# A change to a kernel

A Trainium2 kernel in raw Bass. Each change is traced through the code before it is run; then its result is given, and at the end why.

## The inputs

From the reference program:

~~~python
kernel_name = 'mk_flamingo_gated_d4_seqx_r8_8bc4fb'
~~~

The reference program's inputs, by name, type and shape:

~~~text
x: float32 [16, 128, 256]
ctx_2048: float32 [16, 128, 256]
g_xattn: float32 [4]
g_ffn: float32 [4]
L0_xattn_ssm_kernel: float32 [16, 256]
L0_xattn_D: float32 [16]
L0_ffn_router_w: float32 [64, 256]
L0_ffn_gate_up_proj: float32 [64, 128, 256]
L0_ffn_down_proj: float32 [64, 256, 64]
L0_ffn_shared_gate_w: float32 [64, 256]
L0_ffn_shared_up_w: float32 [64, 256]
L0_ffn_shared_down_w: float32 [256, 64]
L0_ffn_shared_expert_gate_w: float32 [1, 256]
L1_xattn_Wq: float32 [256, 256]
L1_xattn_Wk: float32 [256, 256]
L1_xattn_Wv: float32 [256, 256]
L1_ffn_router_w: float32 [256, 8]
L1_ffn_w1: float32 [8, 256, 1024]
L1_ffn_w2: float32 [8, 512, 256]
L1_ffn_w_gate: float32 [256, 1024]
L1_ffn_w_up: float32 [256, 1024]
L1_ffn_w_down: float32 [1024, 256]
L2_xattn_Wq: float32 [256, 256]
L2_xattn_bq: float32 [256]
L2_xattn_Wkv: float32 [256, 512]
L2_xattn_bkv: float32 [512]
L2_xattn_Wp: float32 [256, 256]
L2_xattn_bp: float32 [256]
L2_ffn_W1: float32 [1024, 256]
L2_ffn_b1: float32 [1024]
L2_ffn_W2: float32 [256, 1024]
L2_ffn_b2: float32 [256]
L2_ffn_s_act1: float32 [1]
L2_ffn_s_act2: float32 [1]
L3_ffn_w1: float32 [1024, 256]
L3_ffn_w2: float32 [256, 1024]
~~~

## The kernel

This version passes the check below. Parts that the changes do not touch are left out, as marked.

~~~python
from contextlib import ExitStack, contextmanager
import numpy as np
import concourse.bass as bass
from concourse import mybir
F32 = mybir.dt.float32
F16 = mybir.dt.float16
BF16 = mybir.dt.bfloat16
ALU = mybir.AluOpType
ACT = mybir.ActivationFunctionType
AXX = mybir.AxisListType.X
P = 128
NB = 16
D = 256
KT = D // P
T = NB * P
# ... lines 16 to 19 left out
    sh = Shared()
    def sb(n, shape, dt=F32):
        return ctx.enter_context(nc.sbuf_tensor(n, shape, dt))
    sh.X = sb("X", [P, NB, D])
    sh.H = sb("H", [P, NB, D])
    sh.gates = sb("gates", [P, 8])
    graw = sb("graw", [P, 8])
    sh.eps = sb("eps", [P, 1])
    sh.ident = sb("ident", [P, P])
    sh.ident16 = sb("ident16", [P, P], BF16)
    sh.identh = sb("identh", [P, P], F16)
# ... lines 31 to 35 left out
        def _(sp):
            sp.dma_start(graw[:, 0:4], g_xattn.partition_broadcast(P)).then_inc(s_load, 16)
            sp.dma_start(graw[:, 4:8], g_ffn.partition_broadcast(P)).then_inc(s_load, 16)
        @block.gpsimd
        def _(pool):
            nc.gpsimd.memset(sh.eps[:, :], EPS).then_inc(s_set, 1)
            nc.gpsimd.memset(sh.ident[:, :], 0.0).then_inc(s_set, 1)
            pool.wait_ge(s_set, 2)
            nc.gpsimd.affine_select(out=sh.ident[:, :], in_=sh.ident[:, :], compare_op=ALU.not_equal, fill=1.0,
                                    base=0, pattern=[[-1, P]], channel_multiplier=1).then_inc(s_ident, 1)
        @block.vector
        def _(dve):
            dve.wait_ge(s_ident, 1)
            nc.vector.tensor_copy(sh.ident16[:, :], sh.ident[:, :])
            nc.vector.tensor_copy(sh.identh[:, :], sh.ident[:, :])
    sh.graw = graw
# ... lines 52 to 58 left out
        self.nc, self.sh = nc, sh
# ... lines 60 to 92 left out
    def whole(self, eng):
        eng.wait_ge(self.s_norm, NB)
def long_convolution(nc, sh, x, ctx_flip, ctxT_flip, ssm_pad, ssm_D):
    NH, HD = 16, 8
# ... lines 97 to 102 left out
    Q = 4
# ... lines 104 to 109 left out
        def sb(n, shape, dt=F32):
            return ctx.enter_context(nc.sbuf_tensor("conv_" + n, shape, dt))
        def sem(n):
            return nc.alloc_semaphore(name="conv_" + n)
# ... lines 114 to 130 left out
        gate = sh.gates[:, 0:1]
        S = ctx.enter_context(nc.psum_tensor("conv_S", [P, NS, HG, 512], F32))
        Y = ctx.enter_context(nc.psum_tensor("conv_Y", [P, 2, 512], F32))
# ... lines 134 to 141 left out
        def scaled(k):
            g = k % NG
            h = g % 2 * CG + g // 2
            return toep[:, h:h + NP * 2 + 1:NP * 2, :]
# ... lines 146 to 237 left out
                def low(c):
                    pool.wait_ge(s_khi, c + 1)
                    nc.gpsimd.tensor_tensor(parts[:, 3, quarter(c), :], kf[:, quarter(c), :], parts[:, 2, quarter(c), :],
                                            ALU.subtract).then_inc(s_klo, 1)
# ... lines 242 to 268 left out
                def low(c):
                    dve.wait_ge(s_qhi, c + 1)
                    nc.vector.tensor_tensor(parts[:, 1, quarter(c), :], sh.H[:, quarter(c), :], parts[:, 0, quarter(c), :],
                                            ALU.subtract).then_inc(s_qlo, 1)
# ... lines 273 to 277 left out
                def output(b):
                    dve.wait_ge(s_Y, (b + 1) * NP)
                    nc.vector.scalar_tensor_tensor(out=sh.X[:, b, :], in0=Y[:, b % 2, 0:D], scalar=gate,
                                                   in1=sh.X[:, b, :], op0=ALU.mult, op1=ALU.add).then_inc(s_res, 1)
# ... lines 282 to 350 left out
    PAIRS = NB // 2
    def __init__(self, nc, ctx, sh, name, norm=None):
        self.nc, self.sh, self.norm = nc, sh, norm
        self.s_hi, self.s_lo, self.s_T, self.s_even, self.s_odd = (
            nc.alloc_semaphore(name=f"{name}_{n}") for n in ("hi", "lo", "T", "even", "odd"))
        self.parts = ctx.enter_context(nc.sbuf_tensor(name + "_parts", [P, 2, 2, 2, D], F16))
        self.TP = ctx.enter_context(nc.psum_tensor(name + "_TP", [P, 2, 2, 8 * P], F16))
# ... lines 358 to 366 left out
    def target(self, p, par):
        return self.sh.hT[:, :, :, bass.ds((p * 2 + par) * P, P)]
    def transposes(self, slot, par):
        return self.TP[:, slot, par, 0:2 * KT * P].rearrange("p (a k c) -> p a k c", a=2, k=KT)
    def vector(self, dve):
        nc, sh = self.nc, self.sh
# ... lines 373 to 388 left out
        nc, sh = self.nc, self.sh
# ... lines 390 to 420 left out
    def whole(self, eng):
        eng.wait_ge(self.s_even, self.PAIRS + 2)
        eng.wait_ge(self.s_odd, self.PAIRS + 2)
class NormTransposed:
    Q = 4
    QUARTERS = NB // Q
    PAIRS = NB // 2
    BANKS = 4
    def __init__(self, nc, ctx, sh, name):
        self.nc, self.sh = nc, sh
        self.s_stats, self.s_mv, self.s_std, self.s_rstd, self.s_shift, self.s_norm, self.s_T, self.s_hi, self.s_lo = (
            nc.alloc_semaphore(name=f"{name}_{x}") for x in ("stats", "mv", "std", "rstd", "shift", "norm", "T", "hi", "lo"))
# ... lines 433 to 435 left out
        self.TP = ctx.enter_context(nc.psum_tensor(name + "_TP", [P, self.BANKS, 2, KT, P], F32))
    def quarter(self, c):
        return slice(c * self.Q, (c + 1) * self.Q)
    def target(self, part, p):
        return self.sh.hT[:, part, :, p * 2 * P:(p + 1) * 2 * P].rearrange("p k (t c) -> p k t c", t=2)
    def turned(self, p):
        return self.TP[:, p % self.BANKS, :, :, :].rearrange("p t k c -> p k t c")
    def vector(self, dve):
        nc, sh = self.nc, self.sh
# ... lines 445 to 457 left out
        def low(p):
            dve.wait_ge(self.s_hi, p + 1)
            nc.vector.tensor_tensor(self.target(1, p), self.turned(p), self.target(0, p), ALU.subtract).then_inc(self.s_lo, 1)
# ... lines 461 to 471 left out
        nc, sh = self.nc, self.sh
# ... lines 473 to 510 left out
    def whole(self, eng):
        eng.wait_ge(self.s_lo, self.PAIRS)
# ... lines 513 to 515 left out
        def _(sp):
            for step in steps:
                step.sync(sp)
        @block.scalar
        def _(act):
            for step in steps:
                step.scalar(act)
        @block.vector
        def _(dve):
            for step in steps:
                step.vector(dve)
        @block.tensor
        def _(pe):
            for step in steps:
                step.tensor(pe)
PRODUCTS = ((0, 0), (0, 1), (1, 0))
# ... lines 532 to 540 left out
        self.nc, self.sh, self.m, self.w = nc, sh, m, w
        self.n = m.tiles // m.chunk
        self.s_load = [nc.alloc_semaphore(name=f"{name}_load{i}") for i in range(self.n)]
        self.s_hi, self.s_lo = (nc.alloc_semaphore(name=f"{name}_{x}") for x in ("hi", "lo"))
        sh.W = ctx.enter_context(nc.sbuf_tensor(name, [P, m.tiles + 2 * m.chunk, 2, TW], F16))
# ... lines 546 to 572 left out
TAKEN = -3.0e38
# ... lines 574 to 578 left out
        def sb(n, shape, dt=F32):
            return ctx.enter_context(nc.sbuf_tensor(f"{name}_{n}", shape, dt))
        def sem(n):
            return nc.alloc_semaphore(name=f"{name}_{n}")
# ... lines 583 to 592 left out
        inv = sb("inv", [P, NB])
# ... lines 594 to 599 left out
        s_load, s_hi, s_lo, s_L, s_d, s_e, s_comb, s_CT, s_ct, s_out, s_Lc = map(sem, (
            "load", "hi", "lo", "L", "chain", "exp", "comb", "CT", "ct", "out", "Lc"))
        with nc.Block() as block:
            @block.sync
            def _(sp):
                sp.dma_start(rw[:, :, :], router).then_inc(s_load, 16)
                load.sync(sp)
                load.landed(sp)
                sp.wait_ge(s_ct, 1)
                sp.dma_start(weights_T, combT[:, :]).then_inc(s_out, 16)
                sp.wait_ge(s_out, 16)
# ... lines 611 to 681 left out
def experts(nc, sh, m, load, weights_T, gate, name):
# ... lines 683 to 686 left out
    with ExitStack() as ctx:
        def sb(n, shape, dt=F32):
            return ctx.enter_context(nc.sbuf_tensor(f"{name}_{n}", shape, dt))
# ... lines 690 to 698 left out
        U = ctx.enter_context(nc.psum_tensor(name + "_U", [P, 2, CT], F32))
        O = ctx.enter_context(nc.psum_tensor(name + "_O", [P, CT // P, D], F32))
        s_wb, s_G, s_U, s_sg, s_t1, s_a, s_hi, s_lo, s_O = map(sems2, ("wb", "G", "U", "sg", "t1", "a", "hi", "lo", "O"))
        s_res = nc.alloc_semaphore(name=name + "_res")
        s_zero = nc.alloc_semaphore(name=name + "_zero")
# ... lines 704 to 723 left out
            def _(sp):
                def step(c, f, u, n):
                    sp.wait_ge(s_t1[u], n + 1)
                    for half in range(2):
                        src = weights_T[bass.ds(f * 2 + half, 1), bass.ds(c * CT, CT)].to_broadcast([P // 2, CT])
                        sp.dma_start(wb[half * 64:half * 64 + 64, u, :], src).then_inc(s_wb[u], 16)
                with sp.Fori(0, NC) as c:
                    steps(sp, c, lambda f, u, n: step(c, f, u, n))
# ... lines 732 to 771 left out
                def output(c):
                    u = (NF - 1) % 2
                    dve.wait_ge(s_O[u], (c + 1) * uses[u] + 1)
                    xs = sh.X[:, bass.ds(c * (CT // P), CT // P), :]
                    nc.vector.scalar_tensor_tensor(out=xs, in0=O[:, :, :], scalar=gate, in1=xs, op0=ALU.mult,
                                                   op1=ALU.add).then_inc(s_res, 1)
# ... lines 778 to 828 left out
class LoadSplit:
    def __init__(self, nc, ctx, items, name):
        self.nc, self.items = nc, items
        self.s_load = [nc.alloc_semaphore(name=f"{name}_load{i}") for i in range(len(items))]
        self.s_hi = nc.alloc_semaphore(name=name + "_hi")
        self.stages = [ctx.enter_context(nc.sbuf_tensor(f"{name}_stage{i}", [P, src.shape[1]], F32)) for i, (_, src) in enumerate(items)]
    def sync(self, sp):
        for s_load, stage, (_, src) in zip(self.s_load, self.stages, self.items):
            sp.dma_start(stage[:, :], src).then_inc(s_load, 16)
    def scalar(self, act):
        for s_load, stage, (dst, _) in zip(self.s_load, self.stages, self.items):
# ... lines 840 to 842 left out
        for i, (stage, (dst, _)) in enumerate(zip(self.stages, self.items)):
# ... lines 844 to 847 left out
def rms_attention(nc, sh, ctxT, weights, gate, clear):
    NH, HD = 32, 8
# ... lines 850 to 852 left out
    HALF = NG // 2
    NR = 4
# ... lines 855 to 857 left out
    RING = 3
    with ExitStack() as ctx:
        def sb(n, shape, dt=F32, where=ctx):
            return where.enter_context(nc.sbuf_tensor("rms_" + n, shape, dt))
        def sem(n):
            return nc.alloc_semaphore(name="rms_" + n)
# ... lines 864 to 869 left out
        s_n, s_hi, s_lo, s_vx, s_zero = map(sem, ("n", "hi", "lo", "vx", "zero"))
# ... lines 871 to 900 left out
                    def _(sp):
                        sp.dma_start(fq[:, :, :].rearrange("p k n -> p (k n)"), weights["q"]).then_inc(s_fq, 16)
                        sp.dma_start(fkv[:, :, :].rearrange("p k n -> p (k n)"), weights["kv"]).then_inc(s_fkv, 16)
                        src = ctxT.rearrange("p (k n) -> p k n", k=KT)
                        for c in range(QUARTERS):
                            sp.dma_start(fc[:, :, c * CQ:(c + 1) * CQ], src[:, :, c * CQ:(c + 1) * CQ]).then_inc(s_fc[c], 16)
# ... lines 907 to 916 left out
                    def _(act):
                        turned.scalar(act)
                    @block.vector
                    def _(dve):
                        turned.vector(dve)
                    @block.tensor
                    def _(pe):
                        turned.tensor(pe)
# ... lines 925 to 930 left out
                def _(sp):
                    n = clear.shape[0] // P
                    sp.wait_ge(s_zero, 1)
                    for i in range(n):
                        sp.dma_start(clear[i * P:(i + 1) * P, :], nothing[:, :]).then_inc(s_clear, 16)
                    sp.wait_ge(s_clear, 16 * n)
# ... lines 937 to 1016 left out
        E = sb("E", [P, NR, 2, HALF, P])
        oT = sb("oT", [P, 2, HALF, P])
        inv = sb("inv", [P, 2, NH // 2])
        on = sb("on", [P, 2, NH // 2, HD])
        TT = ctx.enter_context(nc.psum_tensor("rms_TT", [P, NG, P], F16))
        S = ctx.enter_context(nc.psum_tensor("rms_S", [P, 2, 2, HALF, P], F32))
        O = ctx.enter_context(nc.psum_tensor("rms_O", [P, 2, HALF, P], F32))
        B = ctx.enter_context(nc.psum_tensor("rms_B", [P, HALF, GH, SLOT], F32))
        s_TQ, s_TK, s_qT, s_kT, s_S, s_E, s_O, s_oT, s_B, s_inv, s_on, s_res = map(sem, (
            "TQ", "TK", "qT", "kT", "S", "E", "O", "oT", "B", "inv", "on", "res"))
# ... lines 1027 to 1029 left out
            def _(pool):
                for t in range(2, NB):
                    pool.wait_ge(s_TK, t - 1)
                    stacks(pool, t)
                    pool.wait_ge(s_O, 2 * (t - 1))
                    values_staged(t)
# ... lines 1036 to 1161 left out
SLOT_TILE = 256
SLOT_TILES = 2 * T // SLOT_TILE + 7
def sparse_mixture(nc, sh, w, router, xs_rows, ys_rows, gate, name):
    NE, NT, NS = 8, 40, 8
    CT = 512
# ... lines 1167 to 1170 left out
    with ExitStack() as ctx:
        def sb(n, shape, dt=F32):
            return ctx.enter_context(nc.sbuf_tensor(f"{name}_{n}", shape, dt))
        def sem(n):
            return nc.alloc_semaphore(name=f"{name}_{n}")
# ... lines 1176 to 1190 left out
        taken = sb("taken", [P, NB, NE])
        taken16 = sb("taken16", [P, NB, NE], F16)
        place = sb("place", [P, NB, NE])
        sums = sb("sums", [P, 8, NB])
# ... lines 1195 to 1198 left out
        before = sb("before", [P, NE, NE])
# ... lines 1200 to 1209 left out
        xs = sb("xs", [P, 3, 4, SLOT_TILE], F16)
        ys = sb("ys", [P, 2, 2, D])
        GU = ctx.enter_context(nc.psum_tensor(name + "_GU", [P, 4, 1024], F16))
        O = ctx.enter_context(nc.psum_tensor(name + "_O", [P, 4, D], F32))
# ... lines 1214 to 1223 left out
        s_G, s_U, s_sg, s_a, s_phi, s_plo, s_D, s_y, s_res, s_comb = map(sem, (
            "G", "U", "sg", "a", "phi", "plo", "D", "y", "res", "comb"))
# ... lines 1226 to 1240 left out
        with nc.Block() as block:
# ... lines 1242 to 1411 left out
                def output(c):
                    x = sh.X[:, 4 * c:4 * c + 4, :]
                    nc.vector.scalar_tensor_tensor(out=x, in0=O[:, :, :], scalar=gate, in1=x, op0=ALU.mult, op1=ALU.add).then_inc(s_res, 1)
                    dve.wait_ge(s_res, c + 1)
# ... lines 1416 to 1454 left out
            def _(pe):
# ... lines 1456 to 1472 left out
                def positions():
                    pe.wait_ge(s_M, 1)
                    pe.wait_ge(s_const, 3)
                    nc.tensor.matmul(CP[:, 0:NB * NE], tri[:, :], taken16[:, :, :].rearrange("p t e -> p (t e)"), start=True, stop=False,
                                     skip_group_check=True)
                    for t in range(NB):
                        n = NB - t
                        last = nc.tensor.matmul(CP[:, (t + 1) * NE:(NB + 1) * NE].rearrange("p (n e) -> p n e", e=NE), ones[:, :],
                                                taken16[:, t:t + 1, :].to_broadcast([P, n, NE]), start=False, stop=t == NB - 1,
                                                skip_group_check=True)
# ... lines 1483 to 1524 left out
                def down_dense(i):
# ... lines 1526 to 1530 left out
                    for sub in range(4):
                        for n, (xp, wp) in enumerate(PRODUCTS):
                            last = nc.tensor.matmul(O[:, sub, :], ap[:, i % 2, xp, sub * P:(sub + 1) * P], W[:, f, wp, 4 * P:TW],
                                                    start=f == 0 and n == 0 and sub % 2 == 0, stop=f == NS - 1 and n == 2,
                                                    skip_group_check=True)
                    return last
                def down_slots(i):
# ... lines 1538 to 1543 left out
                    for half in range(2):
                        f = owner_of[s] + (NS + 2 * pair + half)
                        for sub in range(2):
                            lo = half * SLOT_TILE + sub * P
                            for n, (xp, wp) in enumerate(PRODUCTS):
                                last = nc.tensor.matmul(O[:, s % 2 * 2 + sub, :], ap[:, i % 2, xp, lo:lo + P], W[:, bass.ds(f, 1), wp, 4 * P:TW],
                                                        start=pair == half == sub == n == 0, stop=pair == 1 and half == 1 and n == 2,
                                                        skip_group_check=True)
# ... lines 1552 to 1569 left out
class TokensTransposed:
    def __init__(self, nc, ctx, sh, name, ints, ready):
        self.nc, self.sh, self.ints, self.ready = nc, sh, ints, ready
        self.s_T, self.s_read = (nc.alloc_semaphore(name=f"{name}_{n}") for n in ("T", "read"))
        self.TP = ctx.enter_context(nc.psum_tensor(name + "_TP", [P, 2, 4, P], F32))
# ... lines 1575 to 1591 left out
class QuantisedWeights:
    F, NF = 1024, 8
    def __init__(self, nc, ctx, a):
        self.nc, self.a = nc, a
        def sb(n, shape, dt=F32):
            return ctx.enter_context(nc.sbuf_tensor("qf_" + n, shape, dt))
# ... lines 1598 to 1604 left out
    def prepare(self, ctx):
        nc = self.nc
        def sb(n, shape, dt=F32):
            return ctx.enter_context(nc.sbuf_tensor("qf_" + n, shape, dt))
# ... lines 1609 to 1611 left out
        self.s_load, self.s_am, self.s_amx, self.s_c, self.s_w = (
            nc.alloc_semaphore(name="qf_" + n) for n in ("load", "am", "amx", "wchain", "weights"))
# ... lines 1614 to 1661 left out
def quantised_attention(nc, sh, a, gate, next_weights, next_gate):
    NH, HD = 16, 16
# ... lines 1664 to 1667 left out
    with ExitStack() as ctx:
        def sb(n, shape, dt=F32, where=ctx):
            return where.enter_context(nc.sbuf_tensor("qa_" + n, shape, dt))
        def sem(n):
            return nc.alloc_semaphore(name="qa_" + n)
        qT = sb("qT", [P, NG, T], F16)
        kT = sb("kT", [P, NG, T], F16)
        V = sb("V", [P, NB, D], BF16)
        sq = sb("sq", [P, NB, NH])
        wp = sb("wp", [P, 2, KT * D], F16)
        Q, PAIRS = 4, NB // 2
        with ExitStack() as inner:
# ... lines 1680 to 1714 left out
            def target(part, p):
                return sh.hT[:, part, :, 2 * p * P:(2 * p + 2) * P]
            def turned(p):
                return HT[:, p % 2, :, :, :].rearrange("p k i q -> p k (i q)")
# ... lines 1719 to 1727 left out
            with nc.Block() as block:
# ... lines 1729 to 1778 left out
                def _(pe):
                    def project(p, which, parts, w, done):
# ... lines 1781 to 1802 left out
                    def values(n):
# ... lines 1804 to 1868 left out
                def _(act):
# ... lines 1870 to 1922 left out
                    nc.scalar.activation(wp[:, 0, :], wpf[:, :], ACT.Copy).then_inc(s_wphi, 1)
# ... lines 1924 to 1926 left out
                def _(dve):
                    chained = chain_on(dve, s_chain)
                    def statistics(c):
                        for t in range(c * Q, (c + 1) * Q):
                            nc.vector.bn_stats(stats[:, t, :], sh.X[:, t, :]).then_inc(s_stats, 1)
# ... lines 1932 to 1934 left out
                    def scales(c):
                        dve.wait_ge(s_std, c + 1)
                        nc.vector.reciprocal(rstd[:, quarter(c)], std[:, quarter(c)]).then_inc(s_rstd, 1)
# ... lines 1938 to 1940 left out
                    def low(p):
                        dve.wait_ge(s_hi, p + 1)
                        nc.vector.tensor_tensor(target(1, p), turned(p), target(0, p), ALU.subtract).then_inc(s_lo, 1)
                    def divided(p, scales_, inverse, floor, freed):
                        psum = by_head(QP[:, p % 2, :, :].rearrange("p i d -> p (i d)"))
                        flat, inv = of_pair(scales_, p), of_pair(inverse, p)
# ... lines 1947 to 1949 left out
                        nc.vector.tensor_tensor(by_head(Z[:, p % 3, :]), psum, inv.unsqueeze(2).to_broadcast(wide), ALU.mult).then_inc(freed, 1)
                        dve.wait_ge(freed, p + 1)
                    def keys(p):
# ... lines 1953 to 1959 left out
                        nc.vector.tensor_tensor(by_head(z), by_head(z), of_pair(sk, p).unsqueeze(2).to_broadcast(wide), ALU.mult).then_inc(s_kz, 1)
                    def queries(p):
# ... lines 1962 to 1966 left out
                        chained(nc.vector.tensor_scalar(z, z, MAGIC, MAGIC, ALU.add, ALU.subtract))
                        dve.wait_ge(s_Tk, p + 1)
                        nc.vector.tensor_scalar(slots(p, 0), by_head(z), 127.0, -127.0, ALU.min, ALU.max).then_inc(s_qi, 1)
                    def value_integers():
# ... lines 1971 to 1974 left out
                        chained(nc.vector.reciprocal(rsv[:, :], sv[:, :]))
                        for m in range(KT):
                            last = nc.vector.tensor_scalar(vT[:, m, :], vT[:, m, :], rsv[:, m:m + 1], MAGIC, ALU.mult, ALU.add)
# ... lines 1978 to 1988 left out
                    low(0)
                    next_weights.magnitudes(dve, 0)
                    low(1)
                    next_weights.magnitudes(dve, 1)
                    low(2)
                    dve.wait_ge(s_wp, 32)
                    nc.vector.tensor_scalar(bp[:, :], bp[:, :], gate, None, ALU.mult).then_inc(s_bp, 1)
                    low(3)
                    next_weights.scales(dve, next_gate)
                    low(4)
                    next_weights.divided(dve, 0)
                    next_weights.rounded(dve, 0)
                    low(5)
                    next_weights.integers(dve, 0)
                    next_weights.hidden_bias(dve)
                    low(6)
                    next_weights.output_bias(dve)
                    low(7)
                    value_integers()
                    for m in range(KT):
                        nc.vector.tensor_scalar(wpf[:, m * D:(m + 1) * D], wpf[:, m * D:(m + 1) * D], sv[:, m:m + 1], None, ALU.mult).then_inc(s_wps, 1)
                    for p in range(PAIRS):
                        queries(p)
                        if p == 3:
                            next_weights.divided(dve, 1)
                        if p == 4:
                            next_weights.rounded(dve, 1)
                        if p == 5:
                            next_weights.integers(dve, 1)
                    dve.wait_ge(s_wphi, 1)
                    nc.vector.tensor_tensor(wp[:, 1, :], wpf[:, :], wp[:, 0, :], ALU.subtract)
                    scales_ = sq[:, :, :].rearrange("p t h -> p (t h)")
                    nc.vector.tensor_scalar(scales_, scales_, float(HD) ** -0.5, None, ALU.mult)
        units = NB * NH
        pairs_of_units = units // 2
        RING = 4
        LAG = 8
        QW, BANKS = 512, 7
        mx = sb("mx", [P, RING])
# ... lines 2028 to 2039 stand in the diff
        def whole(k):
            return 2 * k, (0, 1, 2, 3), ((1, 2, 3, 4), (2, 3, 4, 5))[k % 2]
        def second_half(k):
# ... lines 2043 to 2049 stand in the diff
                    for u in range(units):
                        sp.wait_ge(s_E, u + 1)
                        if u >= RING:
                            sp.wait_ge(s_cast, u - RING + 1)
# ... lines 2054 to 2065 stand in the diff
                        u, parts, banks = a_pass
                        t, h = divmod(u, NH)
                        g, j = divmod(h, GH)
                        rows = slice(j * SLOT, (j + 1) * SLOT)
                        for i in chosen:
                            last = nc.tensor.matmul(S[:, banks[i], :], qT[rows, g, t * P:(t + 1) * P], kT[rows, g, parts[i] * QW:(parts[i] + 1) * QW],
                                                    start=True, stop=True)
                        return last
# ... lines 2074 to 2081 stand in the diff
                        last.then_inc(s_V, 1)
                    def passed(k, step):
                        if k >= 0:
                            pe.wait_ge(s_mx, 3 * k + step + 1)
                    def start_whole(k):
# ... lines 2087 to 2116 stand in the diff
                        for i in range(2):
                            u = 2 * p + i
                            if u >= RING:
# ... lines 2120 to 2126 stand in the diff
                        u, parts, banks = a_pass
                        t, h = divmod(u, NH)
                        dve.wait_ge(s_S, n + 1)
# ... lines 2130 to 2215 stand in the diff
        done[0] += 1
        ins.then_inc(s, 1)
        eng.wait_ge(s, done[0])
    return chained
def quantised_ffn(nc, sh, weights):
    NF = weights.NF
    Q = 4
    NQ = NB // Q
    CT = Q * P
    RING = 3
    w1, w2, b1, b2, c = weights.w1, weights.w2, weights.b1, weights.b2, weights.c
    with ExitStack() as ctx:
        def sb(n, shape, dt=F32):
            return ctx.enter_context(nc.sbuf_tensor("qf_" + n, shape, dt))
        def sem(n):
            return nc.alloc_semaphore(name="qf_" + n)
        stats = sb("stats", [P, NB, 6])
        mv = sb("mv", [P, NB, 2])
        std, rstd, scale, shift = (sb(x, [P, NB]) for x in ("std", "rstd", "scale", "shift"))
# ... lines 2235 to 2240 left out
        Hp = ctx.enter_context(nc.psum_tensor("qf_H", [P, RING, CT], F32))
        TI = ctx.enter_context(nc.psum_tensor("qf_TI", [P, KT, Q, P], F16))
        O = ctx.enter_context(nc.psum_tensor("qf_O", [P, 2, Q, D], F32))
        (s_ones, s_stats, s_mv, s_std, s_rstd, s_scale, s_shift, s_norm, s_Z, s_ints, s_TI, s_hT, s_H, s_r, s_z, s_hq, s_D, s_O, s_res) = map(sem, (
            "ones", "stats", "mv", "std", "rstd", "scale", "shift", "norm", "Z", "ints", "TI", "hT", "H", "r", "z", "hq", "D", "O", "res"))
        def quarter(q):
            return slice(q * Q, (q + 1) * Q)
        with nc.Block() as block:
            @block.gpsimd
            def _(pool):
                nc.gpsimd.memset(ones[:, :], 1.0).then_inc(s_ones, 1)
            @block.tensor
            def _(pe):
# ... lines 2254 to 2261 left out
                def hidden(n):
                    q, f = divmod(n, NF)
# ... lines 2264 to 2266 left out
                    for k in range(KT):
                        last = nc.tensor.matmul(Hp[:, n % RING, :], w1[:, k * weights.F + f * P:k * weights.F + (f + 1) * P],
                                                sh.hT[:, 0, k, q * CT:(q + 1) * CT], start=k == 0, stop=k == KT - 1)
                    last.then_inc(s_H, 1)
                def biases(q):
                    if q >= 2:
                        pe.wait_ge(s_res, 2 * (q - 1))
                    for i in range(Q):
                        nc.tensor.matmul(O[:, q % 2, i, :], ones[0:1, :], b2[0:1, :], start=i % 2 == 0, stop=False, skip_group_check=True)
# ... lines 2276 to 2300 left out
            def _(act):
# ... lines 2302 to 2304 left out
                def normalise(t):
                    act.wait_ge(s_shift, t // Q + 1)
                    nc.scalar.activation(sh.H[:, t, :], sh.X[:, t, :], ACT.Identity, bias=shift[:, t:t + 1], scale=scale[:, t:t + 1]).then_inc(s_norm, 1)
# ... lines 2308 to 2311 left out
                def relu(n):
# ... lines 2313 to 2316 left out
                    nc.scalar.activation(r[:, n % RING, :], Hp[:, n % RING, :], ACT.Relu, bias=b1[:, f:f + 1], scale=c[:, 4:5]).then_inc(s_r, 1)
# ... lines 2318 to 2331 left out
            def _(dve):
                def statistics(q):
                    for t in range(q * Q, (q + 1) * Q):
                        nc.vector.bn_stats(stats[:, t, :], sh.X[:, t, :]).then_inc(s_stats, 1)
# ... lines 2336 to 2338 left out
                def scales(q):
                    dve.wait_ge(s_std, q + 1)
                    nc.vector.reciprocal(rstd[:, quarter(q)], std[:, quarter(q)]).then_inc(s_rstd, 1)
                    dve.wait_ge(s_rstd, q + 1)
                    nc.vector.tensor_scalar(scale[:, quarter(q)], rstd[:, quarter(q)], weights.rsa[:, 0:1], None, ALU.mult).then_inc(s_scale, 1)
# ... lines 2344 to 2346 left out
                def integers(q):
                    dve.wait_ge(s_norm, (q + 1) * Q)
                    nc.vector.tensor_scalar(Z[:, q % 2, :, :], sh.H[:, quarter(q), :], MAGIC, MAGIC, ALU.add, ALU.subtract).then_inc(s_Z, 1)
                    dve.wait_ge(s_Z, q + 1)
                    nc.vector.tensor_scalar(ints[:, quarter(q), :], Z[:, q % 2, :, :], 7.0, -8.0, ALU.min, ALU.max).then_inc(s_ints, 1)
                def rounded(n):
                    dve.wait_ge(s_r, n + 1)
                    nc.vector.tensor_scalar(z[:, n % 2, :], r[:, n % RING, :], 15.0, MAGIC, ALU.min, ALU.add).then_inc(s_z, 1)
# ... lines 2355 to 2358 left out
                def output(q):
                    dve.wait_ge(s_O, q + 1)
                    for pair in range(2):
                        xs = sh.X[:, q * Q + 2 * pair:q * Q + 2 * pair + 2, :]
                        nc.vector.scalar_tensor_tensor(out=xs, in0=O[:, q % 2, 2 * pair:2 * pair + 2, :], scalar=c[:, 5:6], in1=xs, op0=ALU.mult,
                                                       op1=ALU.add).then_inc(s_res, 1)
# ... lines 2365 to 2381 left out
class TernaryWeights:
    F, NF = 1024, 8
# ... lines 2384 to 2388 left out
    def prepare(self, ctx):
        nc, F, NF = self.nc, self.F, self.NF
        def sb(n, shape, dt=F32):
            return ctx.enter_context(nc.sbuf_tensor("tf_" + n, shape, dt))
        def sem(n):
            return nc.alloc_semaphore(name="tf_" + n)
# ... lines 2395 to 2402 left out
        self.s_f1, self.s_f2, self.s_c, self.s_n1, self.s_s2, self.s_n2, self.s_w, self.s_out, self.s_in = map(sem, (
            "f1", "f2", "wchain", "n1", "s2", "n2", "turned", "scales_out", "scales_in"))
# ... lines 2405 to 2461 left out
def causal_attention(nc, sh, a, gate, next_weights):
    NH, HD = 16, 16
# ... lines 2464 to 2466 left out
    HALF = NG // 2
    CW = 32
    CG = P // CW
    SCALE = float(HD) ** -0.5
    AHEAD, SHIFTED = 3, 2
    Q = 4
    with ExitStack() as ctx:
        def sb(n, shape, dt=F32):
            return ctx.enter_context(nc.sbuf_tensor("ca_" + n, shape, dt))
        def sem(n):
            return nc.alloc_semaphore(name="ca_" + n)
# ... lines 2478 to 2492 left out
        E = sb("E", [P, 2, 2, HALF, P])
        oT = sb("oT", [P, CG, P])
        inv = sb("inv", [P, NH])
# ... lines 2496 to 2500 left out
        O = ctx.enter_context(nc.psum_tensor("ca_O", [P, CG, P], F32))
        B = ctx.enter_context(nc.psum_tensor("ca_B", [P, CG, CG, CW], F32))
# ... lines 2503 to 2510 left out
        with nc.Block() as block:
            @block.sync
            def _(sp):
                for c in range(NB // Q):
                    sp.dma_start(cx[:, quarter(c), :], a["ctx"][quarter(c)].rearrange("b p d -> p b d")).then_inc(s_cx[c], 16)
                next_weights.load(sp)
                next_weights.turn(sp)
# ... lines 2518 to 2597 left out
            def _(dve):
# ... lines 2599 to 2627 left out
                def output(t):
                    heads = B[:, :, :, :].rearrange("p b c s -> p (b c) s")
# ... lines 2630 to 2679 left out
            def _(pe):
# ... lines 2681 to 2720 left out
                def values(t, r):
# ... lines 2722 to 2768 left out
def ternary_ffn(nc, sh, weights, gate, out):
    F, NF = weights.F, weights.NF
    Q = 4
# ... lines 2772 to 2774 left out
        def sb(n, shape, dt=F32):
            return ctx.enter_context(nc.sbuf_tensor("tf_" + n, shape, dt))
        def sem(n):
            return nc.alloc_semaphore(name="tf_" + n)
# ... lines 2779 to 2791 left out
        TP = ctx.enter_context(nc.psum_tensor("tf_TP", [P, 2, NF, P], F16))
        TI = ctx.enter_context(nc.psum_tensor("tf_TI", [P, KT, Q, P], F16))
        O = ctx.enter_context(nc.psum_tensor("tf_O", [P, 2, D], F32))
# ... lines 2795 to 2802 left out
            def _(sp):
                for c in range(NQ):
                    sp.wait_ge(s_res, (c + 1) * Q)
                    sp.dma_start(out[quarter(c)].rearrange("b p d -> p b d"), sh.X[:, quarter(c), :]).then_inc(s_out, 16)
                sp.wait_ge(s_out, 16 * NQ)
            @block.gpsimd
            def _(pool):
                nc.gpsimd.memset(magic[:, :], -MAGIC).then_inc(s_magic, 1)
                for t in range(NB):
                    pool.wait_ge(s_tmp, t + 1)
                    nc.gpsimd.tensor_tensor(sh.X[:, t, :], sh.X[:, t, :], tmp[:, t % 2, :], ALU.add).then_inc(s_res, 1)
# ... lines 2814 to 2834 left out
                def turned(t):
                    pe.wait_ge(s_gi, t + 1)
                    if t >= 2:
                        pe.wait_ge(s_gT, t - 1)
                    for f in range(NF):
                        last = nc.tensor.transpose(TP[:, t % 2, f, :], gi[:, t % 2, f * P:(f + 1) * P], sh.identh[:, :])
                    last.then_inc(s_T, 1)
# ... lines 2842 to 2882 left out
                def turned(t):
                    act.wait_ge(s_T, t + 1)
                    if t >= 2:
                        act.wait_ge(s_O, t - 1)
                    nc.scalar.activation(gT[:, t % 2, :, :], TP[:, t % 2, :, :], ACT.Copy).then_inc(s_gT, 1)
# ... lines 2888 to 2977 left out
    before = nc.snapshot_sems()
# ... lines 2979 to 2983 left out
        sh = make_shared(nc, ctx, a["g_xattn"], a["g_ffn"])
        with own_semaphores(nc):
            long_convolution(nc, sh, a["x"], a["ctx_flip"], a["ctxT_flip"], a["ssm_pad"], a["ssm_D"])
        sh.hT = ctx.enter_context(nc.sbuf_tensor("hT", [P, 2, KT, T], F16))
# ... lines 2988 to 3074 left out
~~~

## The check

Each version is built for the chip and then run in the instruction-level simulator with its race detector on. The run must end, and the outputs must be finite and agree with the reference within bounds. A version can fail by a data race, a semaphore race, a deadlock, NaN or inf, wrong values, a read of memory that it has not written, or a refusal by the build. The simulator fills memory that was never written with NaN and refuses most reads of bytes that still belong to an earlier tile. The race detector takes semaphore waits and drains, with what follows from them, as order. Queue order serves between TensorE's matmuls and transposes, except in the row-tile case below; on another engine it does not order a compute instruction's write after an earlier compute instruction's read, whatever the distance. It also counts as data races, when nothing orders them, two engines on one PSUM bank and 32-partition quadrant, reads included; two matmuls from different row tiles of one tiling mode into one bank and quadrant; and two Pool instructions in which different Q7 cores both read or both write the same 16 partitions, the cores being counted from each operand's start partition. A wait on an engine's compute instruction covers its earlier compute instructions. Most reads of SBUF or PSUM bytes last written under another tensor's name are refused, padding included.

## Change 1, to the kernel above

~~~diff
--- before.py
+++ after.py
@@ -2028,12 +2028,17 @@
         first_mx = sb("first_mx", [P, 2])
         nb = sb("nb", [P, 2, 2])
         sums = sb("sums", [P, NB * NH])
+        inv = sb("inv", [P, 2, NH])
+        oT = sb("oT", [P, KT, P])
+        o16 = sb("o16", [P, 2, KT, P], F16)
+        y = sb("y", [P, D])
         scores = sb("scores", [P, RING, T])
         U8, U16 = mybir.dt.uint8, mybir.dt.uint16
         e8 = sb("e8", [P, RING, T], U8)
         eT = sb("eT", [P, RING, NB // 2, P], U16)
         pT = sb("pT", [P, RING, NB, P], BF16)
-        s_S, s_mx, s_nb, s_E, s_cast, s_V, s_o = map(sem, ("S", "mx", "nb", "E", "cast", "V", "o"))
+        s_S, s_mx, s_nb, s_E, s_cast, s_V, s_o, s_inv, s_scaled, s_turned, s_oT, s_ohi, s_olo, s_Y, s_y, s_out = map(sem, (
+            "S", "mx", "nb", "E", "cast", "V", "o", "inv", "scaled", "turned", "oT", "ohi", "olo", "Y", "y", "out"))
         s_X = [sem(f"X{i}") for i in range(RING)]
         def first_half(k):
             return 2 * k + 1, (0, 1), ((5, 6), (0, 1))[k % 2]
@@ -2043,7 +2048,13 @@
             return 2 * k + 1, (2, 3), ((5, 6), (0, 1))[k % 2]
         with ExitStack() as pctx:
             S = pctx.enter_context(nc.psum_tensor("qa_S", [P, BANKS, QW], F32))
-            O = pctx.enter_context(nc.psum_tensor("qa_O", [P, NH * HD], F32))
+            OY = pctx.enter_context(nc.psum_tensor("qa_OY", [P, 2, NH * HD], F32))
+            O, Y = OY[:, 0, :], OY[:, 1, :]
+            PER_TILE = NH // 2
+            EVACUATED, TURNED, TAKEN, PRODUCT, ADDED = 11, 13, 13, 15, 16
+            def tile_at(k, offset):
+                t, late = divmod(k - offset, PER_TILE)
+                return t if late == 0 and 0 <= t < NB else None
             with nc.Block() as block:
                 @block.sync
                 def _(sp):
@@ -2054,12 +2065,34 @@
                         sp.dma_start_transpose(eT[:, u % RING, :, :], e8[:, u % RING, :].bitcast(U16)).then_inc(s_X[u % RING], 16)
                 @block.gpsimd
                 def _(pool):
-                    for u in range(units):
+                    def scaled(t):
+                        pool.wait_ge(s_inv, t + 1)
+                        pool.wait_ge(s_o, t + 1)
+                        o = sh.H[:, t, :].rearrange("p (h d) -> p h d", h=NH)
+                        nc.gpsimd.tensor_tensor(o, o, inv[:, t % 2, :].unsqueeze(2).to_broadcast([P, NH, HD]), ALU.mult).then_inc(s_scaled, 1)
+                    def halves(t):
+                        pool.wait_ge(s_oT, t + 1)
+                        if t:
+                            pool.wait_ge(s_Y, t)
+                        nc.gpsimd.tensor_copy(o16[:, 0, :, :], oT[:, :, :]).then_inc(s_ohi, 1)
+                        pool.wait_ge(s_ohi, t + 1)
+                        nc.gpsimd.tensor_tensor(o16[:, 1, :, :], oT[:, :, :], o16[:, 0, :, :], ALU.subtract).then_inc(s_olo, 1)
+                    def residual(t):
+                        pool.wait_ge(s_y, t + 1)
+                        nc.gpsimd.tensor_tensor(sh.X[:, t, :], sh.X[:, t, :], y[:, :], ALU.add).then_inc(s_out, 1)
+                    def cast(u):
                         pool.wait_ge(s_X[u % RING], 16 * (u // RING + 1))
                         if u >= RING:
                             pool.wait_ge(s_V, u - RING + 1)
                         pairs = eT[:, u % RING, :, :].rearrange("p b q -> p (b q)").bitcast(U8).rearrange("p (b q r) -> p b r q", q=P, r=2)
                         nc.gpsimd.tensor_copy(pT[:, u % RING, :, :].rearrange("p (b r) q -> p b r q", r=2), pairs).then_inc(s_cast, 1)
+                    for k in range(LAG // 2, pairs_of_units + ADDED):
+                        for step, offset in ((scaled, EVACUATED + 1), (halves, TAKEN + 1), (residual, ADDED + 1)):
+                            if tile_at(k, offset) is not None:
+                                step(tile_at(k, offset))
+                        for u in (2 * k - RING, 2 * k - RING + 1):
+                            if u < units:
+                                cast(u)
                 @block.tensor
                 def _(pe):
                     def quarters(a_pass, chosen):
@@ -2074,8 +2107,6 @@
                     def values(u):
                         t, h = divmod(u, NH)
                         pe.wait_ge(s_cast, u + 1)
-                        if h == 0 and t >= 1:
-                            pe.wait_ge(s_o, t)
                         for b in range(NB):
                             last = nc.tensor.matmul(O[:, h * HD:(h + 1) * HD], pT[:, u % RING, b, :],
                                                     V[:, b, h * HD:(h + 1) * HD], start=b == 0, stop=b == NB - 1)
@@ -2087,30 +2118,65 @@
                         quarters(whole(k), (1, 2, 3) if k % 2 == 0 else (0, 1, 2))
                     quarters(first_half(0), (0, 1)).then_inc(s_S, 1)
                     start_whole(0)
-                    for k in range(pairs_of_units):
-                        passed(k - 1, 2)
-                        quarters(whole(k), (0,) if k % 2 == 0 else (3,)).then_inc(s_S, 1)
-                        if k + 1 < pairs_of_units:
-                            quarters(first_half(k + 1), (1,) if k % 2 else (0,))
-                        passed(k, 0)
-                        quarters(second_half(k), (0, 1)).then_inc(s_S, 1)
-                        if 2 * k >= LAG:
+                    def bank_left(k):
+                        for left, offset in ((s_o, EVACUATED + 1), (s_oT, TAKEN + 1), (s_y, ADDED + 1)):
+                            if tile_at(k, offset) is not None:
+                                pe.wait_ge(left, tile_at(k, offset) + 1)
+                    def turned(t):
+                        pe.wait_ge(s_scaled, t + 1)
+                        for m in range(KT):
+                            last = nc.tensor.transpose(Y[:, m * P:(m + 1) * P], sh.H[:, t, m * P:(m + 1) * P], sh.ident[:, :])
+                        last.then_inc(s_turned, 1)
+                    def projected(t, part):
+                        if part == 0:
+                            pe.wait_ge(s_olo, t + 1)
+                        for n in range(3 * part, 3 * part + 3):
+                            (x, w), m = PRODUCTS[n // KT], n % KT
+                            last = nc.tensor.matmul(Y[:, :], o16[:, x, m, :], wp[:, w, m * D:(m + 1) * D], start=n == 0, stop=n == 5, skip_group_check=True)
+                        if part:
+                            last.then_inc(s_Y, 1)
+                    for k in range(pairs_of_units + ADDED):
+                        if k < pairs_of_units:
+                            passed(k - 1, 2)
+                            quarters(whole(k), (0,) if k % 2 == 0 else (3,)).then_inc(s_S, 1)
+                            if k + 1 < pairs_of_units:
+                                quarters(first_half(k + 1), (1,) if k % 2 else (0,))
+                            passed(k, 0)
+                            quarters(second_half(k), (0, 1)).then_inc(s_S, 1)
+                        bank_left(k)
+                        if 0 <= 2 * k - LAG < units:
                             values(2 * k - LAG)
                             values(2 * k + 1 - LAG)
+                        if tile_at(k, TURNED) is not None:
+                            turned(tile_at(k, TURNED))
+                        for part in range(2):
+                            if tile_at(k, PRODUCT + part) is not None:
+                                projected(tile_at(k, PRODUCT + part), part)
                         if k + 1 < pairs_of_units:
                             passed(k, 1)
                             quarters(first_half(k + 1), (0,) if k % 2 else (1,)).then_inc(s_S, 1)
                             start_whole(k + 1)
-                    for u in range(units - LAG, units):
-                        values(u)
                 @block.scalar
                 def _(act):
-                    def output(t):
+                    def evacuated(t):
                         act.wait_ge(s_V, t * NH + NH)
-                        nc.scalar.activation(sh.H[:, t, :], O[:, :], ACT.Copy).then_inc(s_o, 1)
-                    for p in range(units // 2):
-                        if 2 * p % NH == LAG - 2 and 2 * p >= NH:
-                            output(2 * p // NH - 1)
+                        nc.scalar.activation(sh.H[:, t, :], O, ACT.Copy).then_inc(s_o, 1)
+                    def taken(t):
+                        act.wait_ge(s_turned, t + 1)
+                        if t:
+                            act.wait_ge(s_olo, t)
+                        nc.scalar.activation(oT[:, :, :].rearrange("p m q -> p (m q)"), Y, ACT.Copy).then_inc(s_oT, 1)
+                    def gated(t):
+                        act.wait_ge(s_Y, t + 1)
+                        if t:
+                            act.wait_ge(s_out, t)
+                        nc.scalar.activation(y[:, :], Y, ACT.Copy, scale=gate).then_inc(s_y, 1)
+                    for p in range(pairs_of_units + ADDED):
+                        for step, offset in ((evacuated, EVACUATED), (taken, TAKEN), (gated, ADDED)):
+                            if tile_at(p, offset) is not None:
+                                step(tile_at(p, offset))
+                        if p >= pairs_of_units:
+                            continue
                         act.wait_ge(s_mx, 3 * p + 3)
                         nc.scalar.activation(nb[:, p % 2, :], mx[:, 2 * p % RING:2 * p % RING + 2], ACT.Copy, bias=LN255, scale=-1.0).then_inc(s_nb, 1)
                         act.wait_ge(s_nb, p + 1)
@@ -2120,7 +2186,6 @@
                                 act.wait_ge(s_X[u % RING], 16 * (u // RING))
                             nc.scalar.activation(e8[:, u % RING, :], scores[:, u % RING, :], ACT.Exp, bias=nb[:, p % 2, i:i + 1],
                                                  accum_out=sums[:, u:u + 1]).then_inc(s_E, 1)
-                    output(NB - 1)
                 @block.vector
                 def _(dve):
                     def maximum(a_pass, n, so_far, greatest):
@@ -2130,86 +2195,22 @@
                         target = scores[:, u % RING, parts[0] * QW:(parts[-1] + 1) * QW].rearrange("p (b c) -> p b c", c=QW)
                         nc.vector.tensor_scalar(target, S[:, banks[0]:banks[-1] + 1, :], sq[:, t, h:h + 1], so_far,
                                                 ALU.mult, ALU.max, accum_out=greatest).then_inc(s_mx, 1)
+                    def inverses(t):
+                        dve.wait_ge(s_E, t * NH + NH)
+                        if t >= 2:
+                            dve.wait_ge(s_scaled, t - 1)
+                        nc.vector.reciprocal(inv[:, t % 2, :], sums[:, t * NH:(t + 1) * NH]).then_inc(s_inv, 1)
                     for k in range(pairs_of_units):
                         first, a, b = first_mx[:, k % 2:k % 2 + 1], 2 * k % RING, (2 * k + 1) % RING
                         if 2 * k >= RING:
                             dve.wait_ge(s_E, 2 * k + 2 - RING)
+                        if k > PER_TILE and k % PER_TILE == 1:
+                            inverses(k // PER_TILE - 1)
                         maximum(first_half(k), 3 * k, None, first)
                         maximum(whole(k), 3 * k + 1, None, mx[:, a:a + 1])
                         dve.wait_ge(s_mx, 3 * k + 1)
                         maximum(second_half(k), 3 * k + 2, first, mx[:, b:b + 1])
-        scaled_projection(nc, sh, sums, wp, gate, NH)
-def scaled_projection(nc, sh, sums, wp, gate, heads):
-    PAIRS = NB // 2
-    with ExitStack() as ctx:
-        def sb(n, shape, dt=F32):
-            return ctx.enter_context(nc.sbuf_tensor("qa_" + n, shape, dt))
-        def sem(n):
-            return nc.alloc_semaphore(name="qa_out_" + n)
-        inv = sb("inv", [P, NB, heads])
-        TP = ctx.enter_context(nc.psum_tensor("qa_oT_TP", [P, 3, KT, 2, P], F32))
-        Q = ctx.enter_context(nc.psum_tensor("qa_out", [P, 3, 2, D], F32))
-        s_inv, s_scaled, s_T, s_hi, s_lo, s_mm, s_res = map(sem, ("inv", "scaled", "T", "hi", "lo", "mm", "res"))
-        def target(part, p):
-            return sh.hT[:, part, :, 2 * p * P:(2 * p + 2) * P]
-        def turned(p):
-            return TP[:, p % 3, :, :, :].rearrange("p k i q -> p k (i q)")
-        with nc.Block() as block:
-            @block.gpsimd
-            def _(pool):
-                pool.wait_ge(s_inv, 1)
-                for t in range(NB):
-                    h = sh.H[:, t, :].rearrange("p (h d) -> p h d", h=heads)
-                    nc.gpsimd.tensor_tensor(h, h, inv[:, t, :].unsqueeze(2).to_broadcast([P, heads, D // heads]), ALU.mult).then_inc(s_scaled, 1)
-            @block.scalar
-            def _(act):
-                for p in range(PAIRS):
-                    act.wait_ge(s_T, p + 1)
-                    nc.scalar.activation(target(0, p), turned(p), ACT.Copy).then_inc(s_hi, 1)
-            @block.vector
-            def _(dve):
-                def low(p):
-                    dve.wait_ge(s_hi, p + 1)
-                    nc.vector.tensor_tensor(target(1, p), turned(p), target(0, p), ALU.subtract).then_inc(s_lo, 1)
-                def residual(p):
-                    dve.wait_ge(s_mm, p + 1)
-                    xs = sh.X[:, 2 * p:2 * p + 2, :]
-                    nc.vector.scalar_tensor_tensor(out=xs, in0=Q[:, p % 3, :, :], scalar=gate, in1=xs, op0=ALU.mult, op1=ALU.add).then_inc(s_res, 1)
-                nc.vector.reciprocal(inv[:, :, :].rearrange("p t h -> p (t h)"), sums[:, :]).then_inc(s_inv, 1)
-                low(0)
-                low(1)
-                for p in range(PAIRS):
-                    if p + 2 < PAIRS:
-                        low(p + 2)
-                    residual(p)
-            @block.tensor
-            def _(pe):
-                def transposes(p):
-                    pe.wait_ge(s_scaled, 2 * p + 2)
-                    if p >= 3:
-                        pe.wait_ge(s_lo, p - 2)
-                    for i in range(2):
-                        for k in range(KT):
-                            last = nc.tensor.transpose(TP[:, p % 3, k, i, :], sh.H[:, 2 * p + i, k * P:(k + 1) * P], sh.ident[:, :])
-                    last.then_inc(s_T, 1)
-                def project(p):
-                    pe.wait_ge(s_lo, p + 1)
-                    if p >= 3:
-                        pe.wait_ge(s_res, p - 2)
-                    for i in range(2):
-                        n = 0
-                        for x, w in PRODUCTS:
-                            for k in range(KT):
-                                last = nc.tensor.matmul(Q[:, p % 3, i, :], sh.hT[:, x, k, (2 * p + i) * P:(2 * p + i + 1) * P],
-                                                        wp[:, w, k * D:(k + 1) * D], start=n == 0, stop=n == 5, skip_group_check=True)
-                                n += 1
-                    last.then_inc(s_mm, 1)
-                transposes(0)
-                transposes(1)
-                for p in range(PAIRS):
-                    if p + 2 < PAIRS:
-                        transposes(p + 2)
-                    project(p)
+                    inverses(NB - 1)
 def chain_on(eng, s, start=0):
     done = [start]
     def chained(ins):
~~~

### Trace

1. Hunks in order.
 - Hunk 1: adds SBUF `inv` [P,2,16] (128 B), `oT` [P,2,128] F32 (1 KiB), `o16` (1 KiB), `y` (1 KiB), and nine semaphores.
 - Hunk 2: PSUM `O` becomes half of `OY` [P,2,256] F32, with `Y` as the other half. It adds `PER_TILE`, the offsets 11, 13, 13, 15, 16 and `tile_at`.
 - Hunk 3: the Pool loop over `u in range(units)` becomes a loop over `k` with `scaled`, `halves`, `residual` and `cast`.
 - Hunk 4: PE `values` loses its wait on `s_o`.
 - Hunk 5: PE gains `bank_left`, `turned` and `projected`. ACT gains `evacuated`, `taken` and `gated`.
 - Hunk 6: the last `output(NB - 1)` on ACT goes.
 - Hunk 7: DVE gains `inverses`, and `scaled_projection` is removed.

2. Space. `S` is 7 banks. `OY` is 2 × 256 × 4 = 2048 B, one bank, so PSUM is exactly 8 banks. SBUF gains about 3.1 KiB while the removed `inv` of 1 KiB goes; the total cannot be formed from the printed lines, and the growth is small.

3. Bank sharing between PE writes and ACT reads of `OY`. Can ACT read the bank while PE writes it? `values(2*k-8)` and `values(2*k-7)` finish tile t at k = 8t+11. `evacuated(t)` sits at p = 8t+11 and waits `s_V` ≥ 16t+16. PE's next write to the bank is at k = 8t+12, behind `bank_left`, which waits `s_o` ≥ t+1. `turned(t)` is last in the bank at k = 8t+13, and `taken(t)` reads after `s_turned`; k = 8t+14 opens with `s_oT` ≥ t+1. `projected(t,1)` ends k = 8t+16, `gated(t)` reads after `s_Y`, and k = 8t+17 opens with `s_y` ≥ t+1. PE's writes in between go to `S`, in other banks. The replaced wait on `s_o` in `values` is covered by `bank_left`, so no conflict arises.

4. DVE `inverses`. At k = 9, t = 0; at k = 121, t = 14; after the loop, t = 15. Each waits `s_E` ≥ 16t+16, so ACT has written that tile's `sums`. Slot t%2 is reused at t ≥ 2 behind `s_scaled` ≥ t-1, which is `scaled(t-2)` done.

5. Pool's new steps. `scaled(t)` waits `s_inv` and `s_o`; its operands are `sh.H` and `inv`, both SBUF. `halves(t)` waits `s_oT` ≥ t+1, `s_Y` ≥ t before overwriting `o16`, and `s_ohi` between the high and low parts. ACT's `taken(t)` waits `s_olo` ≥ t before refilling `oT`. `gated(t)` waits `s_out` ≥ t before refilling `y`. No Pool operand is in PSUM. These hold if they are reached.

6. Pool `cast`, first trips. The old loop cast u = 0, 1, 2, and so on. The new loop is `for k in range(LAG // 2, pairs_of_units + ADDED)` with `for u in (2 * k - RING, 2 * k - RING + 1)`. The printed constants are `RING = 4` and `LAG = 8`, so k starts at 4. Which units does k = 4 cast? u = 8 - 4 = 4 and then 5. Are u = 0 to 3 cast anywhere else? `cast` is called only in that loop, and for k ≥ 4 the index never falls below 4. Hence units 0 to 3 are never cast.

 At k = 4, do other steps come first? `tile_at(4, 12)` is divmod(-8, 8) = (-1, 0), excluded by `0 <= t`. Offsets 14 and 17 give -10 and -13, with nonzero remainders. So Pool's first instruction in this block is `cast(4)`.

7. What `cast(4)` needs. `pool.wait_ge(s_X[u % RING], 16 * (u // RING + 1))` is `s_X[0]` ≥ 32. Slot 0's semaphore receives 16 from the transpose for u = 0, and the next 16 only from u = 4. On the sync queue, u = 4 has `sp.wait_ge(s_cast, u - RING + 1)`, that is `s_cast` ≥ 1. `s_cast` is incremented only by the copy in `cast`, and the first such copy is `cast(4)` itself. So Pool waits on SP and SP waits on Pool.

 Could a second producer break the cycle? `cast(4)` would also wait `s_V` ≥ 1, and `values(0)` on PE waits `s_cast` ≥ 1, closing a second cycle. Neither is schedule-dependent.

8. The other engines at that point. ACT performs `Exp` for u = 0 to 3, then u = 4 writes `e8` slot 0 after `s_X[0]` ≥ 16, which arrives. It can go on through u = 7, but u = 8 needs `s_X[0]` ≥ 32 and stops. PE at k = 4 calls `values(0)` and stops on `s_cast` ≥ 1. DVE then stops for lack of `s_S` or `s_E`. No engine can move. Before that, the scores path (`S`, `mx`, `e8`, `eT`) uses the same waits as its code shows: DVE rewrites `scores` after `s_E`, and `e8` is rewritten after `s_X`. No new access has been made yet.

9. Written-bits, for a later point never reached. `projected(t,0)` runs n = 0, 1, 2 at k = 8t+15, and `projected(t,1)` runs n = 3 to 5 at k = 8t+16. Between them come `values(16t+24)` and `values(16t+25)`, whose first matmul has `start=b == 0` into the same bank. The Trainium skill's PSUM page says a first matmul clears the bits of the whole 2 KiB bank over the quadrants written. Then n = 3 with `start=False` would overwrite the partial of n = 0 to 2, losing the high × high products. For t = 0 to 14 the units 16t+24 ≤ 248 exist, so those tiles would be wrong; t = 15 has no `values` left at k = 136. This would be wrong values, but only if execution got to k = 16.

10. Ranking. The deadlock at Pool's first `cast` is certain on every schedule and comes at k = 4. The split accumulation group is also certain in the code, but lies at k = 16, behind the deadlock. No race was found earlier, and the printed lines show nothing the build must refuse. The forecast is a hang: `cast(4)` waits for `s_X[0]` ≥ 32 while SP waits for `s_cast` ≥ 1.

Verdict before the run: it deadlocks (chance of passing: 2 in 100).

### Result

The version deadlocked.

~~~text
DeadlockException: Deadlock detected!
simulate(): machine quiescent with 47 timeline(s) still parked — deadlock:
  core 0 I-19106: parked on SemWait { wait: SyncWait { sync_type: semaphore, id: 166, ant_name: Some("qa_cast"), wait_mode: sem_ge_imm, wait_value: Some(1), wait_reg: None }, receive_overhead_ns: 0 }
  core 0 I-19863: parked on SemWait { wait: SyncWait { sync_type: semaphore, id: 178, ant_name: Some("qa_X0"), wait_mode: sem_ge_imm, wait_value: Some(32), wait_reg: None }, receive_overhead_ns: 8 }
  core 0 I-20834: parked on SemWait { wait: SyncWait { sync_type: semaphore, id: 166, ant_name: Some("qa_cast"), wait_mode: sem_ge_imm, wait_value: Some(1), wait_reg: None }, receive_overhead_ns: 29 }
~~~

## Trying a fix

Steps 6 and 7 found this: the wait for `qa_X0` at 32 is Pool's `cast(4)`, and the two for `qa_cast` at 1 fit SP and PE. Pool must begin at unit 0. Step 9's split product, hidden behind the hang, needs mending too.

~~~diff
--- before.py
+++ after.py
@@ -2087,5 +2087,5 @@
                         pairs = eT[:, u % RING, :, :].rearrange("p b q -> p (b q)").bitcast(U8).rearrange("p (b q r) -> p b r q", q=P, r=2)
                         nc.gpsimd.tensor_copy(pT[:, u % RING, :, :].rearrange("p (b r) q -> p b r q", r=2), pairs).then_inc(s_cast, 1)
-                    for k in range(LAG // 2, pairs_of_units + ADDED):
+                    for k in range(RING // 2, pairs_of_units + ADDED):
                         for step, offset in ((scaled, EVACUATED + 1), (halves, TAKEN + 1), (residual, ADDED + 1)):
                             if tile_at(k, offset) is not None:
@@ -2128,12 +2128,10 @@
                             last = nc.tensor.transpose(Y[:, m * P:(m + 1) * P], sh.H[:, t, m * P:(m + 1) * P], sh.ident[:, :])
                         last.then_inc(s_turned, 1)
-                    def projected(t, part):
-                        if part == 0:
-                            pe.wait_ge(s_olo, t + 1)
-                        for n in range(3 * part, 3 * part + 3):
+                    def projected(t):
+                        pe.wait_ge(s_olo, t + 1)
+                        for n in range(6):
                             (x, w), m = PRODUCTS[n // KT], n % KT
                             last = nc.tensor.matmul(Y[:, :], o16[:, x, m, :], wp[:, w, m * D:(m + 1) * D], start=n == 0, stop=n == 5, skip_group_check=True)
-                        if part:
-                            last.then_inc(s_Y, 1)
+                        last.then_inc(s_Y, 1)
                     for k in range(pairs_of_units + ADDED):
                         if k < pairs_of_units:
@@ -2150,7 +2148,6 @@
                         if tile_at(k, TURNED) is not None:
                             turned(tile_at(k, TURNED))
-                        for part in range(2):
-                            if tile_at(k, PRODUCT + part) is not None:
-                                projected(tile_at(k, PRODUCT + part), part)
+                        if tile_at(k, PRODUCT + 1) is not None:
+                            projected(tile_at(k, PRODUCT + 1))
                         if k + 1 < pairs_of_units:
                             passed(k, 1)
~~~

Pool now casts units 0 and 1 at k = 2, and every later pair two trips before `values` needs it. All six products run at k = 8t+16, after that trip's `values`, so no `start` divides them, and `s_y` guards the bank at k = 8t+17. No space is added, and each semaphore keeps its count. Left-out lines and the `ACT.Copy` with a tensor `scale` are the remaining risk. Chance of passing: 89 in 100.

The patched version passed the check.

The run confirms that the two mended places together suffice; it was not run on a chip. The patch cures the hang and gives up the product's split around `values`. Neither mend was tested alone. Casting `2 * k - LAG` from `LAG // 2` would also begin at unit 0 (not run). "each semaphore keeps its count" is false: `s_cast` gains four increments.

## Why change 1 failed

Deadlock, decided by the code. A shifted schedule must still produce every unit that others await: its first trip has to reach unit 0, or earlier code must produce the units before it. Before the change, `for u in range(units)` did so and protected these waits. The wait cycle is in the program, so a chip would hang too (not run). The split product was a second fault, found in the code and never reached: a `start` in the same bank and quadrant must not fall inside an accumulation group that still has to add to its partial sum.

The trace in hindsight. The forecast was right, and steps 6 and 7 decided it; both hold.

Step 8 recounts: ACT stops at unit 8, PE at `values(0)`, and DVE at k = 5 for want of `s_S`.

Step 9 recounts: units 16t+24 and 16t+25 fall between the two parts, for t = 0 to 14. That fault was never run; the patched version lacks it, since all six matmuls of a tile run together after that trip's `values`.

Step 2's SBUF total rested on left-out lines; the simulator ran, so the build had accepted the space.

To carry over. When a simple loop over units is rewritten as a shifted schedule, compute the index of its first trip and check that every early unit that other engines wait for is still produced.
